# A change to a kernel

A Trainium2 kernel in raw Bass. Each change is traced through the code before it is run; then its result is given, and at the end why.

## The inputs

From the reference program:

~~~python
kernel_name = 'mk_flamingo_gated_d1_seqx_r8_e96fe5'
~~~

The reference program's inputs, by name, type and shape:

~~~text
x: float32 [16, 64, 512]
ctx_1024: float32 [16, 64, 128]
g_xattn: float32 [1]
g_ffn: float32 [1]
L0_xattn_Wq: float32 [64, 64]
L0_xattn_Wk: float32 [64, 64]
L0_xattn_Wv: float32 [64, 64]
L0_xattn_Wskip: float32 [64, 64]
L0_ffn_c1_w: float32 [16, 512]
L0_ffn_c2_w: float32 [1792, 16]
L0_ffn_w1: float32 [1792, 512]
L0_ffn_w2t: float32 [1792, 512]
~~~

## The kernel

This version passes the check below. Parts that the changes do not touch are left out, as marked.

~~~python
import concourse.bass as bass
from concourse import mybir
from contextlib import ExitStack
def flamingo_gated_layer(
    nc: bass.Bass,
    x: bass.AP,
    ctx: bass.AP,
    g_both: bass.AP,
    Wkq: bass.AP,
    WvsT: bass.AP,
    c1T: bass.AP,
    c2T8: bass.AP,
    w1T: bass.AP,
    w2: bass.AP,
    out: bass.AP,
):
    f32 = mybir.dt.float32
    f32r = mybir.dt.float32r
    bf16 = mybir.dt.bfloat16
    ALU = mybir.AluOpType
    ACT = mybir.ActivationFunctionType
    AX = mybir.AxisListType
    P = 128
    B, C, N = x.shape
    M = ctx.shape[2]
    R = c1T.shape[2]
    NF = w1T.shape[1]
    F = NF * P
    BLK = 32
    TILES = B * C // P
    PAIR = P // C
    ND = N // P
    NP = TILES // 2
    W = 2 * P
    STEPS = NF // 2
    GF = 4
    GROUPS = [(g, min(GF, NF - g)) for g in range(0, NF, GF)]
    NG = len(GROUPS)
    GW = GF * P
    FIRSTS = 4
    EARLY = 3
    EPS = 1e-5
    POOL_CHUNKS = tuple(range(8))
    POOL_BOTH = (2, 3)
# ... lines 45 to 47 left out
    with stack:
        def sb(name, shape, dt=f32):
            return stack.enter_context(nc.sbuf_tensor(name, shape, dt))
        def bank(name):
            return stack.enter_context(nc.psum_tensor(name, [P, 512], f32))
        def sem(name):
            return stack.enter_context(nc.semaphore(name))
        def sb_under(name, other, shape, dt=f32r):
            at = nc.sbuf_base
            made = sb(other, shape, dt)
            at = at + (-at) % 32
            words = shape[1] * shape[2] * (2 if dt == bf16 else 4) // 4
            return made, nc.alloc_sbuf_tensor_at(name, [P, words], f32, offset=at)
# ... lines 61 to 70 left out
        WT = sb("WT", [P, 2, 2, P], f32r)
        WT_hi, WT_lo = WT[:, :, 0, :], WT[:, :, 1, :]
        ident = sb("ident", [P, P])
        doubling = sb("doubling", [P, GW], bf16)
# ... lines 75 to 83 left out
        rows = sb("rows", [P, TILES, N])
# ... lines 85 to 108 left out
        mv2 = sb("mv2", [P, 2])
        rstd2 = sb("rstd2", [P, 1])
        xf = sb("xf", [P, N])
        xfT = sb("xfT", [P, 2, 2, ND, W], f32r)
# ... lines 113 to 120 left out
        HT_ps = [bank("HT0"), bank("HT1")]
        ffn_ps = [bank("ffn0"), bank("ffn1")]
        att_ps = [bank("att0"), bank("att1")]
        in_ps = [bank("in0"), bank("in1")]
        last_banks = [ffn_ps[1], att_ps[0]]
        other = xfT[:, 1, :, :, :].rearrange("p a d w -> p (a d w)")
        def up_of(t):
            return centred if t == 1 else up
        def ctx_parts(t):
            return ctx_tile1 if t == 1 else ctx_std
        def ctx_hi(t):
            return ctx_parts(t)[:, 0, :]
        def ctx_lo(t):
            return ctx_parts(t)[:, 1, :]
        def up_hi(t):
            return other[:, 0:N] if t == 1 else up_parts[:, 0, :]
        def up_lo(t):
            return other[:, N:2 * N] if t == 1 else up_parts[:, 1, :]
        def A_hi(t):
            return other[:, 2 * N:2 * N + 256] if t == 1 else A_parts[:, 0, :]
        def A_lo(t):
            return other[:, 2 * N + 256:3 * N] if t == 1 else A_parts[:, 1, :]
        def v_hi(t):
            return other[:, 3 * N:3 * N + 256] if t == 1 else v_parts[:, 0, :]
        def v_lo(t):
            return other[:, 3 * N + 256:4 * N] if t == 1 else v_parts[:, 1, :]
        def probs(t):
            flat_p = h[:].rearrange("p s w -> p (s w)") if t == 1 else probs_std[:]
            return flat_p.rearrange("p (j b m) -> p j b m", j=ND, b=PAIR)
        def PT_hi(t):
            flat_p = hT_hi[:].rearrange("p s w -> p (s w)") if t == 1 else PT_parts[:, 0, :]
            return flat_p.rearrange("p (s b n) -> p s b n", s=2, b=PAIR)
        def PT_lo(t):
            flat_p = hT_lo[:].rearrange("p s w -> p (s w)") if t == 1 else PT_parts[:, 1, :]
            return flat_p.rearrange("p (s b n) -> p s b n", s=2, b=PAIR)
        def e_ps(t, half):
            return ffn_ps[half] if t == 1 else att_ps[half]
        def AV_ps(t):
            return in_ps[1] if t == 1 else att_ps[0]
        def v_ps(t):
            return in_ps[0][:, 2 * M:4 * M] if t == 0 else AV_ps(t)[:, 2 * M:4 * M]
        def xattn_ps(t):
            return e_ps(t, 0)
        def xf_ps(t):
            return HT_ps[0] if t == 0 else e_ps(t, 1)
        def t_ps(t):
            return in_ps[t % 2]
        def HT_bank(m):
            return ffn_ps[m - 2] if m in (2, 3) else HT_ps[m % 2]
        s_x = [sem("x0_in"), sem("x1_in"), sem("x23_in"), sem("xrest_in")]
        s_Wkq = sem("Wk_Wq_in")
        s_WT = sem("Wv_Wskip_in")
        s_c1 = sem("c1_in")
        s_c2 = [sem("c2_first_in"), sem("c2_rest_in")]
        s_g = sem("gates_in")
        s_ctx = [sem("ctx01_in"), sem("ctxrest_in")]
        s_w1 = [sem(f"w1_{n}_in") for n in range(STEPS)]
        s_w2 = [sem(f"w2_{n}_in") for n in range(STEPS)]
        s_first = [sem(f"first{n}_turned") for n in range(FIRSTS)]
        s_out = sem("out_written")
# ... lines 181 to 225 left out
        AV_lo_ready = sem("AV_lo_ready")
# ... lines 227 to 235 left out
        x2_ready = sem("x2_ready")
# ... lines 237 to 240 left out
        xf_ready = sem("xf_ready")
        xf_turned = sem("xf_turned")
        xfT_hi_ready = sem("xfT_hi_ready")
        xfT_lo_ready = sem("xfT_lo_ready")
# ... lines 245 to 252 left out
        relu_ready = sem("relu_ready")
        h_ready = sem("h_ready")
        hT_hi_ready = sem("hT_hi_ready")
        hT_lo_ready = sem("hT_lo_ready")
        down_done = sem("down_done")
        ffn_done = sem("ffn_done")
        out_ready = sem("out_ready")
        CONSTS = 4
        PARTS = 5
        def flat(ap):
            return ap.rearrange("p a b -> p (a b)")
        def choice(t, g):
            return (t // 2 * NG + g) * 2 + t % 2
        def step(p, s):
            return p * STEPS + s
        def dve_chunks(k):
            return sum(1 for j in range(k + 1) if j not in POOL_CHUNKS)
        def pool_chunks(k):
            return sum(1 for j in range(k + 1) if j in POOL_CHUNKS)
        def act_chunks(k):
            return sum(1 for j in range(k + 1) if j not in POOL_BOTH)
        def three_passes(ps, lhs_hi, lhs_lo, rhs_hi, rhs_lo, start=True, stop=True):
            nc.tensor.matmul(ps, lhs_hi, rhs_hi, start=start, stop=False)
            nc.tensor.matmul(ps, lhs_hi, rhs_lo, start=False, stop=False)
            return nc.tensor.matmul(ps, lhs_lo, rhs_hi, start=False, stop=stop)
        def A_block(part, b):
            return part[b * C:(b + 1) * C, b * M:(b + 1) * M]
        def v_blocks(part):
            return part.rearrange("p (k c) -> p k c", c=C)[:, 0:2 * PAIR:PAIR + 1, :]
        def v_of(ps):
            return ps.rearrange("p (b c) -> p b c", b=PAIR)
        def group_cols(g):
            return slice(GROUPS[g][0] * P, (GROUPS[g][0] + GROUPS[g][1]) * P)
        block = stack.enter_context(nc.Block())
        @block.sync
        def _(sp):
            def load_w1(n):
                sp.dma_start(w1_raw[:, 2 * n:2 * n + 2, :], w1T[:, 2 * n:2 * n + 2, :]).then_inc(s_w1[n], 16)
            sp.dma_start(rows[:, 0, :], x_rows[:, 0, :]).then_inc(s_x[0], 16)
            sp.dma_start(ctx_all[:, 0:2, :], ctx[:, 0:2, :]).then_inc(s_ctx[0], 16)
            sp.dma_start(rows[:, 1, :], x_rows[:, 1, :]).then_inc(s_x[1], 16)
            load_w1(0)
            sp.dma_start(c1_raw[:], c1T).then_inc(s_c1, 16)
            load_w1(1)
            sp.dma_start(c2_raw[:, 0:GW], c2T8[:, 0:GW]).then_inc(s_c2[0], 16)
            load_w1(2)
            load_w1(3)
            sp.dma_start(c2_raw[:, GW:], c2T8[:, GW:]).then_inc(s_c2[1], 16)
            sp.dma_start(ctx_all[:, 2:, :], ctx[:, 2:, :]).then_inc(s_ctx[1], 16)
            sp.dma_start(rows[:, 2:4, :], x_rows[:, 2:4, :]).then_inc(s_x[2], 16)
            load_w1(4)
            load_w1(5)
            load_w1(6)
            for n in range(STEPS):
                sp.dma_start(w2_raw[:, 2 * n:2 * n + 2, :], w2[:, 2 * n:2 * n + 2, :]).then_inc(s_w2[n], 16)
            sp.dma_start(rows[:, 4:, :], x_rows[:, 4:, :]).then_inc(s_x[3], 16)
            def turn_first(t, g):
                n = choice(t, g)
                k0, chunks = GROUPS[g]
                sp.wait_ge(first_ready, n + 1)
                if t >= 2:
                    sp.wait_ge(h_ready, step(t // 2 - 1, (k0 + chunks) // 2 - 1) + 1)
                i = t % 2
                sp.dma_start(firstT[:, k0:k0 + chunks, i * P:(i + 1) * P], first[:, n % FIRSTS, 0:chunks * P],
                             transpose=True).then_inc(s_first[n % FIRSTS], 16)
            def store(t):
                sp.wait_ge(out_ready, t + 1)
                sp.dma_start(out_rows[:, t, :], rows[:, t, :]).then_inc(s_out, 16)
            turn_first(0, 0)
            turn_first(1, 0)
            for p in range(NP):
                a, b = 2 * p, 2 * p + 1
                for g in range(1, NG):
                    turn_first(a, g)
                    turn_first(b, g)
                if p < NP - 1:
                    turn_first(a + 2, 0)
                    turn_first(b + 2, 0)
                    store(a)
                    store(b)
            store(TILES - 2)
            parts = len(last_banks)
            for n in range(parts):
                sp.wait_ge(out_ready, TILES + n)
                cs = slice(n * N // parts, (n + 1) * N // parts)
                sp.dma_start(out_rows[:, TILES - 1, cs], rows[:, TILES - 1, cs]).then_inc(s_out, 16)
            sp.wait_ge(s_out, 16 * (TILES - 1 + parts))
        @block.gpsimd
        def _(pool):
# ... lines 342 to 350 left out
            def x_rstd_step(t):
                pool.wait_ge(x_var_ready, t + 1)
                nc.gpsimd.tensor_tensor(x_rstd[:, t:t + 1], x_var[:, t:t + 1], minus_half[:], ALU.pow).then_inc(x_rstd_ready, 1)
            def mean1(t):
                pool.wait_ge(x_sum_ready, t - EARLY + 1)
                nc.gpsimd.tensor_tensor(neg_mean[:], x_sum[:], minus_over_n[:], ALU.mult).then_inc(neg_mean_ready, 1)
            def rstd1_step(t):
                n = t - EARLY + 1
                pool.wait_ge(square_sum_ready, n)
                nc.gpsimd.tensor_tensor(var_eps[:], square_sum[:], over_n[:], ALU.mult).then_inc(var1_ready, 1)
                pool.wait_ge(var1_ready, n * 2 - 1)
                nc.gpsimd.tensor_tensor(var_eps[:], var_eps[:], eps[:], ALU.add).then_inc(var1_ready, 1)
                pool.wait_ge(var1_ready, n * 2)
                nc.gpsimd.tensor_tensor(rstd1[:], var_eps[:], minus_half[:], ALU.pow).then_inc(rstd1_ready, 1)
            def ctx_low(t):
                pool.wait_ge(ctx_hi_ready, t + 1)
                nc.gpsimd.tensor_tensor(ctx_lo(t), ctx_all[:, t, :], ctx_hi(t).bitcast(f32), ALU.subtract).then_inc(ctx_lo_ready, 1)
            def WT_low():
                pool.wait_ge(WT_hi_ready, 1)
                nc.gpsimd.tensor_tensor(WT_lo, WT_raw[:], WT_hi.bitcast(f32), ALU.subtract).then_inc(WT_lo_ready, 1)
            def rstd2_step(t):
                pool.wait_ge(var2_ready, t + 1)
                nc.gpsimd.tensor_tensor(rstd2[:], var2[:], minus_half[:], ALU.pow).then_inc(rstd2_ready, 1)
            def up_low(t):
                pool.wait_ge(up_hi_ready, t + 1)
                nc.gpsimd.tensor_tensor(up_lo(t), up_of(t)[:], up_hi(t).bitcast(f32), ALU.subtract).then_inc(up_lo_ready, 1)
            def normalise(t, half):
                pool.wait_ge(inv_sum_ready, t * 2 + half + 1)
                js = slice(half * ND // 2, (half + 1) * ND // 2)
                cols = slice(half * ND * PAIR // 2, (half + 1) * ND * PAIR // 2)
                pr = probs(t)[:, js, :, :].rearrange("p j b m -> p (j b) m")
                nc.gpsimd.tensor_tensor(pr, pr, inv_sum[:, t % 2, cols].unsqueeze(2).to_broadcast([P, ND * PAIR // 2, M]),
                                        ALU.mult).then_inc(probs_ready, 1)
            def w1_high(k):
                pool.wait_ge(s_w1[k // 2], 16)
                nc.gpsimd.tensor_copy(w1T_hi[:, k, :], w1_raw[:, k, :]).then_inc(w1_pool_hi_ready, 1)
            def w1_low(k):
                if k in POOL_BOTH:
                    pool.wait_ge(w1_pool_hi_ready, POOL_BOTH.index(k) + 1)
                else:
                    pool.wait_ge(w1_hi_ready, act_chunks(k))
                nc.gpsimd.tensor_tensor(w1T_lo[:, k, :], w1_raw[:, k, :], w1T_hi[:, k, :].bitcast(f32), ALU.subtract
                                        ).then_inc(w1_pool_lo_ready, 1)
            def c1_low():
                pool.wait_ge(c1_hi_ready, 1)
                nc.gpsimd.tensor_tensor(c1T_parts[:, :, :, 1, :], c1_raw[:].unsqueeze(2).to_broadcast([P, ND, P // 2 // R, R]),
                                        c1T_parts[:, :, :, 0, :].bitcast(f32), ALU.subtract).then_inc(c1_lo_ready, 1)
            def c2_low(g):
                pool.wait_ge(c2_hi_ready, g + 1)
                rs, cs = slice(0, 2 * R), group_cols(g)
                nc.gpsimd.tensor_tensor(c2T[rs, cs], c2_raw[rs, cs], c2T[rs, cs].bitcast(f32), ALU.subtract).then_inc(c2_ready, 1)
            def w2_low(k):
                pool.wait_ge(w2_hi_ready, k + 1)
                nc.gpsimd.tensor_tensor(w2_lo[:, k, :], w2_raw[:, k, :], w2_hi[:, k, :].bitcast(f32), ALU.subtract
                                        ).then_inc(w2_lo_ready, 1)
            def hT_low(p, s):
                m = step(p, s)
                pool.wait_ge(hT_hi_ready, m + 1)
                nc.gpsimd.tensor_tensor(hT_lo[:, m % 2, :], h[:, m % 2, :], hT_hi[:, m % 2, :].bitcast(f32), ALU.subtract
                                        ).then_inc(hT_lo_ready, 1)
            def identity():
                nc.gpsimd.memset(ident[:], 0.0).then_inc(zeroed, 1)
                pool.wait_ge(zeroed, 1)
                nc.gpsimd.affine_select(out=ident[:], in_=ident[:], compare_op=ALU.not_equal, fill=1.0, base=0,
                                        pattern=[[-1, P]], channel_multiplier=1).then_inc(ident_ready, 1)
            def zero_t():
                nc.gpsimd.memset(t_parts[:].bitcast(f32), 0.0).then_inc(parts_zeroed, 1)
# ... lines 418 to 515 left out
        def _(act):
# ... lines 517 to 519 left out
            def mean(t):
                if t == EARLY:
                    act.wait_ge(up_lo_ready, 1)
                    act.wait_ge(s_x[2], 16)
                else:
                    act.wait_ge(up_ready, t - EARLY)
                if t == 4:
                    act.wait_ge(s_x[3], 16)
                nc.scalar.activation(centred[:], rows[:, t, :], ACT.Copy, accum_out=x_sum[:]).then_inc(x_sum_ready, 1)
            def centre(t):
                n = t - EARLY + 1
                act.wait_ge(neg_mean_ready, n)
                nc.scalar.activation(centred[:], centred[:], ACT.Identity, bias=neg_mean[:]).then_inc(centred_ready, 1)
                act.wait_ge(centred_ready, n)
                act.wait_ge(up_lo_ready, t - 1)
                nc.scalar.activation(up[:], centred[:], ACT.Square, accum_out=square_sum[:]).then_inc(square_sum_ready, 1)
            def norm1(t):
                n = t - EARLY + 1
                act.wait_ge(rstd1_ready, n)
                nc.scalar.activation(up[:], centred[:], ACT.Copy, scale=rstd1[:]).then_inc(up_ready, 1)
            def up_high(t):
                if t < EARLY:
                    act.wait_ge(x_up_ready, t + 1)
                else:
                    act.wait_ge(up_ready, t - EARLY + 1)
                if t >= 2:
                    act.wait_ge(xattn_done, 1 if t == 2 else t)
                nc.scalar.activation(up_hi(t), up_of(t)[:], ACT.Copy).then_inc(up_hi_ready, 1)
            def ctx_high(t):
                act.wait_ge(s_ctx[0 if t < 2 else 1], 16)
                if t >= 2:
                    act.wait_ge(AV_done, 1 if t == 2 else t)
                nc.scalar.activation(ctx_hi(t), ctx_all[:, t, :], ACT.Copy).then_inc(ctx_hi_ready, 1)
            def A_high(t):
                for b in range(PAIR):
                    last = nc.scalar.activation(A_block(A_hi(t), b), AV_ps(t)[b * C:(b + 1) * C, 0:M], ACT.Copy)
                return last
            def v_high(t):
                nc.scalar.activation(v_blocks(v_hi(t)), v_of(v_ps(t)[:, 0:M]), ACT.Copy).then_inc(AV_hi_ready, 1)
            def AV_high(t):
                act.wait_ge(AV_done, t + 1)
                A_high(t)
                v_high(t)
            def exps(t, half):
                act.wait_ge(neg_max_ready, t * 2 + half + 1)
                for jj in range(ND // 2):
                    for b in range(PAIR):
                        j = half * ND // 2 + jj
                        col = j * PAIR + b
                        at = (jj * PAIR + b) * M
                        last = nc.scalar.activation(probs(t)[:, j, b, :], e_ps(t, half)[:, at:at + M], ACT.Exp,
                                                    bias=neg_max[:, t % 2, col:col + 1], accum_out=row_sum[:, t % 2, col:col + 1])
                last.then_inc(exp_ready, 1)
            def PT_high(t, half):
                act.wait_ge(probs_turned, t * 2 + half + 1)
                nc.scalar.activation(flat(PT_hi(t)[:, half, :, :]), e_ps(t, half)[:], ACT.Copy).then_inc(PT_hi_ready, 1)
            def xfT_high(t):
                act.wait_ge(xf_turned, t + 1)
                nc.scalar.activation(xfT[:, t // 2 % 2, 0, :, t % 2 * P:(t % 2 + 1) * P],
                                     xf_ps(t)[:].rearrange("p (d f) -> p d f", d=ND), ACT.Copy).then_inc(xfT_hi_ready, 1)
            def t_high(t):
                act.wait_ge(t_done, t + 1)
                if t == 0:
                    act.wait_ge(parts_zeroed, PARTS)
                nc.scalar.activation(t_parts[0:3 * P // 4, t % 4, :], t_ps(t)[0:3 * P // 4, 0:P], ACT.Copy)
                nc.scalar.activation(t_parts[3 * P // 4:, t % 4, :], t_ps(t)[3 * P // 4:, P:2 * P], ACT.Copy).then_inc(t_hi_ready, 1)
            def relu(p, s):
                m = step(p, s)
                act.wait_ge(HT_done, m + 1)
                nc.scalar.activation(HT_bank(m)[:], HT_bank(m)[:], ACT.Relu).then_inc(relu_ready, 1)
            def hT_high(p, s):
                m = step(p, s)
                act.wait_ge(h_ready, m + 1)
                if m >= 2 and (m - 1) % STEPS:
                    act.wait_ge(down_done, m - 1 - (m - 1) // STEPS)
                elif m >= 2:
                    act.wait_ge(ffn_done, 2 * ((m - 1) // STEPS))
                nc.scalar.activation(hT_hi[:, m % 2, :], h[:, m % 2, :], ACT.Copy).then_inc(hT_hi_ready, 1)
            def w1_high(k):
                act.wait_ge(s_w1[k // 2], 16)
                nc.scalar.activation(w1T_hi[:, k, :], w1_raw[:, k, :], ACT.Copy).then_inc(w1_hi_ready, 1)
            def w2_high(k):
                act.wait_ge(s_w2[k // 2], 16)
                nc.scalar.activation(w2_hi[:, k, :], w2_raw[:, k, :], ACT.Copy).then_inc(w2_hi_ready, 1)
            def c2_high(g):
                act.wait_ge(s_c2[0 if g == 0 else 1], 16)
                nc.scalar.activation(c2T[:, group_cols(g)], c2_raw[:, group_cols(g)], ACT.Copy).then_inc(c2_hi_ready, 1)
            def tanh_table():
                act.wait_ge(consts_ready, 1)
                nc.scalar.activation(tanh_g[:, 0:1], eps[:], ACT.Tanh).then_inc(tanh_ready, 1)
            def tanh_gates():
                act.wait_ge(s_g, 16)
                act.wait_ge(tanh_ready, 1)
                nc.scalar.activation(tanh_g[:], gates[:], ACT.Tanh).then_inc(tanh_ready, 1)
            def G_high():
                act.wait_ge(wprod_ready, 1)
                nc.scalar.activation(G_hi[:], HT_ps[0][:, 0:P], ACT.Copy, scale=float(C) ** -0.5).then_inc(G_hi_ready, 1)
            def WT_high():
                act.wait_ge(s_WT, 16)
                nc.scalar.activation(WT_hi, WT_raw[:], ACT.Copy).then_inc(WT_hi_ready, 1)
            def A0_high():
                act.wait_ge(parts_zeroed, PARTS - 1)
                act.wait_ge(A0_done, 1)
                A_high(0).then_inc(A0_hi_ready, 1)
            def v0_high():
                act.wait_ge(AV_done, 1)
                v_high(0)
            def c1_high():
                act.wait_ge(s_c1, 16)
                nc.scalar.activation(c1T_parts[:, :, :, 0, :], c1_raw[:].unsqueeze(2).to_broadcast([P, ND, P // 2 // R, R]), ACT.Copy
                                     ).then_inc(c1_hi_ready, 1)
# ... lines 631 to 645 left out
            exps(0, 0)
            exps(0, 1)
            exps(1, 0)
            PT_high(0, 0)
            exps(1, 1)
            PT_high(0, 1)
            PT_high(1, 0)
            w1_high(4)
            c2_high(1)
            ctx_high(2)
            PT_high(1, 1)
            w1_high(5)
            w2_high(0)
            w2_high(1)
            w2_high(2)
            xfT_high(0)
            w1_high(6)
            w1_high(7)
            w1_high(8)
            xfT_high(1)
            t_high(0)
            AV_high(2)
            up_high(2)
            t_high(1)
            exps(2, 0)
            exps(2, 1)
            relu(0, 0)
            w2_high(3)
            c2_high(2)
            ctx_high(3)
            w1_high(9)
            relu(0, 1)
            w1_high(10)
            w2_high(4)
            PT_high(2, 0)
# ... lines 681 to 785 left out
        def _(dve):
            nc.vector.memset(doubling[:], 2.0).then_inc(doubling_ready, 1)
            dve.wait_ge(doubling_ready, 1)
            nc.vector.memset(doubling[:].rearrange("p (b i) -> p b i", i=BLK)[:, :, 0:1], 0.0).then_inc(doubling_ready, 1)
            def x_stats_step(t):
                dve.wait_ge(s_x[t], 16)
                nc.vector.bn_stats(x_stats[:, t, :], rows[:, t, :]).then_inc(x_stats_ready, 1)
                dve.wait_ge(x_stats_ready, t + 1)
                nc.vector.bn_aggr(x_mv[:, t, :], x_stats[:, t, :]).then_inc(x_mv_ready, 1)
                dve.wait_ge(x_mv_ready, t + 1)
                nc.vector.tensor_tensor(x_var[:, t:t + 1], x_mv[:, t, 1:2], eps[:], ALU.add).then_inc(x_var_ready, 1)
            def x_up(t):
                dve.wait_ge(x_rstd_ready, t + 1)
                if t == 2:
                    dve.wait_ge(up0_lo_ready, 1)
                nc.vector.tensor_scalar(up_of(t)[:], rows[:, t, :], x_mv[:, t, 0:1], x_rstd[:, t:t + 1], ALU.subtract, ALU.mult
                                        ).then_inc(x_up_ready, 1)
            def A_rest(t):
                for b in range(PAIR):
                    last = nc.vector.tensor_tensor(A_block(A_lo(t), b), AV_ps(t)[b * C:(b + 1) * C, 0:M],
                                                   A_block(A_hi(t), b).bitcast(f32), ALU.subtract)
                return last
            def v_rest(t):
                return nc.vector.tensor_tensor(v_blocks(v_lo(t)), v_of(v_ps(t)[:, 0:M]), v_blocks(v_hi(t)).bitcast(f32),
                                               ALU.subtract)
            def AV_low(t):
                dve.wait_ge(AV_hi_ready, t + 1)
                A_rest(t)
                if t == 1:
                    v_rest(t).then_inc(AV_lo_ready, 1)
                    return
                v_rest(t).then_inc(AV_rest_ready, 1)
                dve.wait_ge(AV_rest_ready, t - 1)
                for b in range(PAIR):
                    lo = A_block(A_lo(t), b)
                    nc.vector.tensor_tensor(lo, AV_ps(t)[b * C:(b + 1) * C, M:2 * M], lo.bitcast(f32), ALU.add)
                lo = v_blocks(v_lo(t))
                nc.vector.tensor_tensor(lo, v_of(v_ps(t)[:, M:2 * M]), lo.bitcast(f32), ALU.add).then_inc(AV_lo_ready, 1)
            def row_max(t, half):
                w = ND * PAIR // 2
                dve.wait_ge(energy_done, t * 2 + half + 1)
                nc.vector.tensor_reduce(neg_max[:, t % 2, half * w:(half + 1) * w], e_ps(t, half)[:].rearrange("p (k m) -> p k m", m=M),
                                        AX.X, ALU.max, negate=True).then_inc(neg_max_ready, 1)
            def inv_sums(t, half):
                w = ND * PAIR // 2
                dve.wait_ge(exp_ready, t * 2 + half + 1)
                nc.vector.reciprocal(inv_sum[:, t % 2, half * w:(half + 1) * w], row_sum[:, t % 2, half * w:(half + 1) * w]
                                     ).then_inc(inv_sum_ready, 1)
            def PT_low(t, half):
                dve.wait_ge(PT_hi_ready, t * 2 + half + 1)
                nc.vector.tensor_tensor(flat(PT_lo(t)[:, half, :, :]), e_ps(t, half)[:], flat(PT_hi(t)[:, half, :, :]).bitcast(f32),
                                        ALU.subtract).then_inc(PT_lo_ready, 1)
            def x2_step(t):
                dve.wait_ge(xattn_done, t + 1)
                if t == 0:
                    dve.wait_ge(tanh_ready, 2)
                nc.vector.scalar_tensor_tensor(rows[:, t, :], xattn_ps(t)[:], tanh_g[:, 0:1], rows[:, t, :], ALU.mult, ALU.add
                                               ).then_inc(x2_ready, 1)
                dve.wait_ge(x2_ready, t + 1)
                nc.vector.bn_stats(stats2[:], rows[:, t, :]).then_inc(stats2_ready, 1)
                dve.wait_ge(stats2_ready, t + 1)
                nc.vector.bn_aggr(mv2[:], stats2[:]).then_inc(mv2_ready, 1)
                dve.wait_ge(mv2_ready, t + 1)
                nc.vector.tensor_tensor(var2[:], mv2[:, 1:2], eps[:], ALU.add).then_inc(var2_ready, 1)
            def xf_step(t):
                dve.wait_ge(rstd2_ready, t + 1)
                if t:
                    dve.wait_ge(xf_turned, t)
                nc.vector.tensor_scalar(xf[:], rows[:, t, :], mv2[:, 0:1], rstd2[:], ALU.subtract, ALU.mult).then_inc(xf_ready, 1)
            def xfT_low(t):
                dve.wait_ge(xfT_hi_ready, t + 1)
                cs = slice(t % 2 * P, (t % 2 + 1) * P)
                nc.vector.tensor_tensor(xfT[:, t // 2 % 2, 1, :, cs], xf_ps(t)[:].rearrange("p (d f) -> p d f", d=ND),
                                        xfT[:, t // 2 % 2, 0, :, cs].bitcast(f32), ALU.subtract).then_inc(xfT_lo_ready, 1)
            def t_low(t):
                dve.wait_ge(t_hi_ready, t + 1)
                rs = slice(P // 2, 3 * P // 4)
                nc.vector.tensor_tensor(t_parts[rs, t % 4, :], t_ps(t)[rs, 0:P], t_parts[rs, t % 4, :].bitcast(f32), ALU.subtract
                                        ).then_inc(t_lo_ready, 1)
            def w1_low(k):
                dve.wait_ge(w1_hi_ready, act_chunks(k))
                nc.vector.tensor_tensor(w1T_lo[:, k, :], w1_raw[:, k, :], w1T_hi[:, k, :].bitcast(f32), ALU.subtract
                                        ).then_inc(w1_lo_ready, 1)
            def find_max(t, g):
                w = GROUPS[g][1] * P
                n = choice(t, g)
                dve.wait_ge(inter_done, n + 1)
                if n >= 2:
                    dve.wait_ge(is_max_ready, n - 1)
                blocks = in_ps[n % 2][:, 0:w].rearrange("p (b i) -> p b i", i=BLK)
                maxima = blk_max[:, n % 2, 0:w // BLK]
                nc.vector.tensor_reduce(maxima, blocks, AX.X, ALU.max).then_inc(blk_max_ready, 1)
                dve.wait_ge(blk_max_ready, n + 1)
                nc.vector.tensor_tensor(blocks, blocks, maxima.unsqueeze(2).to_broadcast([P, w // BLK, BLK]),
                                        ALU.is_equal).then_inc(is_max_ready, 1)
            def scan(t, g):
                w = GROUPS[g][1] * P
                n = choice(t, g)
                dve.wait_ge(is_max_ready, n + 1)
                if n >= FIRSTS:
                    dve.wait_ge(s_first[n % FIRSTS], 16 * (n // FIRSTS))
                nc.vector.tensor_tensor_scan(first[:, n % FIRSTS, 0:w], doubling[:, 0:w], in_ps[n % 2][:, 0:w], 0.0,
                                             ALU.mult, ALU.add).then_inc(first_ready, 1)
            def choose(t, g):
                find_max(t, g)
                scan(t, g)
            def mask(p, s):
                m = step(p, s)
                for t in (2 * p, 2 * p + 1):
                    n = choice(t, 2 * s // GF)
                    dve.wait_ge(s_first[n % FIRSTS], 16 * (n // FIRSTS + 1))
                dve.wait_ge(relu_ready, m + 1)
                if m >= 2:
                    dve.wait_ge(hT_lo_ready, m - 1)
                nc.vector.scalar_tensor_tensor(h[:, m % 2, :], flat(firstT[:, 2 * s:2 * s + 2, :]), 1.0, HT_bank(m)[:],
                                               ALU.is_equal, ALU.mult).then_inc(h_ready, 1)
            def result(t):
                banks = last_banks if t == TILES - 1 else ffn_ps[t % 2:t % 2 + 1]
                for n, bank in enumerate(banks):
                    dve.wait_ge(ffn_done, t + n + 1)
                    cs = slice(n * N // len(banks), (n + 1) * N // len(banks))
                    nc.vector.scalar_tensor_tensor(rows[:, t, cs], bank[:, cs], tanh_g[:, 1:2], rows[:, t, cs],
                                                   ALU.mult, ALU.add).then_inc(out_ready, 1)
            def G_low():
                dve.wait_ge(G_hi_ready, 1)
                nc.vector.scalar_tensor_tensor(G_lo[:], HT_ps[0][:, 0:P], float(C) ** -0.5, G_hi[:].bitcast(f32),
                                               ALU.mult, ALU.subtract).then_inc(G_lo_ready, 1)
            def ctx0_low():
                dve.wait_ge(ctx_hi_ready, 1)
                nc.vector.tensor_tensor(ctx_lo(0), ctx_all[:, 0, :], ctx_hi(0).bitcast(f32), ALU.subtract).then_inc(ctx0_lo_ready, 1)
            def A0_low():
                dve.wait_ge(parts_zeroed, PARTS - 1)
                dve.wait_ge(A0_hi_ready, 1)
                A_rest(0).then_inc(A0_lo_ready, 1)
            def up0_low():
                dve.wait_ge(up_hi_ready, 1)
                nc.vector.tensor_tensor(up_lo(0), up[:], up_hi(0).bitcast(f32), ALU.subtract).then_inc(up0_lo_ready, 1)
            def v0_low():
                dve.wait_ge(AV_hi_ready, 1)
                v_rest(0).then_inc(AV_lo_ready, 1)
            dve.wait_ge(consts_ready, CONSTS)
            x_stats_step(0)
# ... lines 928 to 936 left out
            row_max(0, 0)
            row_max(0, 1)
            row_max(1, 0)
            row_max(1, 1)
            inv_sums(0, 0)
            inv_sums(0, 1)
            inv_sums(1, 0)
            PT_low(0, 0)
            inv_sums(1, 1)
            PT_low(0, 1)
            PT_low(1, 0)
            x_stats_step(2)
            x_up(2)
            x2_step(0)
            PT_low(1, 1)
            xf_step(0)
            x2_step(1)
            xfT_low(0)
            xf_step(1)
            w1_low(8)
            xfT_low(1)
            t_low(0)
            AV_low(2)
            find_max(0, 0)
            t_low(1)
            scan(0, 0)
            row_max(2, 0)
            row_max(2, 1)
            choose(1, 0)
            inv_sums(2, 0)
            inv_sums(2, 1)
            choose(0, 1)
            mask(0, 0)
            mask(0, 1)
            PT_low(2, 0)
            PT_low(2, 1)
# ... lines 973 to 1014 left out
            for p in range(1, NP):
# ... lines 1016 to 1060 left out
                if p < NP - 1:
                    xfT_low(b)
                if a + 2 < TILES:
                    AV_low(a + 2)
                if p < NP - 1:
                    t_low(b)
                    scan(a, 0)
                    find_max(b, 0)
                    scan(b, 0)
                    result(2 * p)
                if a + 2 < TILES:
                    row_max(a + 2, 0)
                    row_max(a + 2, 1)
                if p < NP - 1:
                    result(2 * p + 1)
            result(TILES - 2)
            result(TILES - 1)
        @block.tensor
        def _(pe):
            def keep_busy(n):
                for _ in range(n):
                    nc.tensor.matmul(HT_ps[1][:], doubling[:, 0:P], doubling[:], start=True, stop=True)
            def AV(t):
                pe.wait_ge(ctx_lo_ready, t)
                if t == 2:
                    pe.wait_ge(x2_ready, 1)
                elif t > 2:
                    pe.wait_ge(x2_ready, t)
                ps = AV_ps(t)
                if t == 1:
                    three_passes(ps[:, 0:M], G_hi[:], G_lo[:], ctx_hi(t), ctx_lo(t))
                    three_passes(v_ps(t)[:, 0:M], ctx_hi(t), ctx_lo(t), WT_hi[:, 0, :], WT_lo[:, 0, :]).then_inc(AV_done, 1)
                    return
                nc.tensor.matmul(ps[:, 0:2 * M], G_hi[:], flat(ctx_parts(t)[:]), start=True, stop=False)
                nc.tensor.matmul(ps[:, 0:M], G_lo[:], ctx_hi(t), start=False, stop=True)
                nc.tensor.matmul(v_ps(t), ctx_hi(t), flat(WT[:, 0, :, :]), start=True, stop=False)
                nc.tensor.matmul(v_ps(t)[:, 0:M], ctx_lo(t), WT_hi[:, 0, :], start=False, stop=True).then_inc(AV_done, 1)
            def energy(t):
                if t == 0:
                    pe.wait_ge(A0_lo_ready, 1)
                    pe.wait_ge(up0_lo_ready, 1)
                else:
                    pe.wait_ge(AV_lo_ready, t + 1)
                    pe.wait_ge(up_lo_ready, t)
                if t > 2:
                    pe.wait_ge(xfT_lo_ready, t)
                for j in range(ND):
                    js = slice(j * P, (j + 1) * P)
                    cs = slice(j % 2 * PAIR * M, (j % 2 + 1) * PAIR * M)
                    last = three_passes(e_ps(t, j // 2)[:, cs], up_hi(t)[:, js], up_lo(t)[:, js], A_hi(t), A_lo(t))
                    if j % 2:
                        last.then_inc(energy_done, 1)
            def turn_probs(t, half):
                if t == 0:
                    pe.wait_ge(ident_ready, 1)
                pe.wait_ge(probs_ready, t * 2 + half + 1)
                for b in range(PAIR):
                    for jj in range(ND // 2):
                        at = (b * ND // 2 + jj) * P
                        last = nc.tensor.transpose(e_ps(t, half)[:, at:at + P], probs(t)[:, half * ND // 2 + jj, b, :], ident[:])
                last.then_inc(probs_turned, 1)
            def xattn(t):
                ps = xattn_ps(t)[:]
                pe.wait_ge(PT_lo_ready, t * 2 + 1)
                three_passes(ps, WT_hi[:, 1, :], WT_lo[:, 1, :], up_hi(t), up_lo(t), True, False)
                pe.wait_ge(PT_hi_ready, t * 2 + 2)
                if t == 0:
                    pe.wait_ge(AV_lo_ready, 1)
                for b in range(PAIR):
                    vs = slice(PAIR * b * C, PAIR * (b + 1) * C)
                    nc.tensor.matmul(ps, v_hi(t)[:, vs], PT_hi(t)[:, :, b, :], start=False, stop=False)
                    nc.tensor.matmul(ps, v_lo(t)[:, vs], PT_hi(t)[:, :, b, :], start=False, stop=False)
                pe.wait_ge(PT_lo_ready, t * 2 + 2)
                for b in range(PAIR):
                    vs = slice(PAIR * b * C, PAIR * (b + 1) * C)
                    last = nc.tensor.matmul(ps, v_hi(t)[:, vs], PT_lo(t)[:, :, b, :], start=False, stop=b == PAIR - 1)
                last.then_inc(xattn_done, 1)
            def turn_xf(t):
                pe.wait_ge(xf_ready, t + 1)
                for d in range(ND):
                    last = nc.tensor.transpose(xf_ps(t)[:, d * P:(d + 1) * P], xf[:, d * P:(d + 1) * P], ident[:])
                last.then_inc(xf_turned, 1)
            def low_rank(t):
                pe.wait_ge(xfT_lo_ready, t + 1)
                if t == 0:
                    pe.wait_ge(c1_lo_ready, 1)
                    pe.wait_ge(AV_lo_ready, 1)
                elif t == 1:
                    pe.wait_ge(AV_lo_ready, 2)
                else:
                    pe.wait_ge(first_ready, choice(t - 2, 2 + t % 2) + 1)
                for d in range(ND):
                    last = nc.tensor.matmul(t_ps(t)[:, 0:2 * P], c1T_parts[:, d, :, :, :].rearrange("p a s r -> p (a s r)"),
                                            xfT[:, t // 2 % 2, :, d, t % 2 * P:(t % 2 + 1) * P], start=d == 0, stop=d == ND - 1)
                last.then_inc(t_done, 1)
            def inter(t, g):
                k0, n = GROUPS[g]
                c = choice(t, g)
                if g == 0:
                    pe.wait_ge(t_lo_ready, t + 1)
                if t < 2:
                    pe.wait_ge(c2_ready, g + 1)
                if g == NG - 1 and t % 2 == 0 and t + 2 < TILES:
                    pe.wait_ge(t_lo_ready, t + 3)
                if c >= 2:
                    pe.wait_ge(first_ready, c - 1)
                nc.tensor.matmul(in_ps[c % 2][:, 0:n * P], t_parts[:, t % 4, :], c2T[:, k0 * P:(k0 + n) * P],
                                 start=True, stop=True).then_inc(inter_done, 1)
            def w1_wait(k):
                if k in POOL_CHUNKS:
                    pe.wait_ge(w1_pool_lo_ready, pool_chunks(k))
                else:
                    pe.wait_ge(w1_lo_ready, dve_chunks(k))
            def HT_bank_wait(m):
                if m == 2:
                    pe.wait_ge(x2_ready, 2)
                elif m == 3:
                    pe.wait_ge(xfT_lo_ready, 2)
                elif m in (4, 5):
                    pe.wait_ge(h_ready, m - 3)
                elif m > 5:
                    pe.wait_ge(h_ready, m - 1)
            def HT(p, s):
                m = step(p, s)
                if s == 0:
                    pe.wait_ge(xfT_lo_ready, 2 * p + 2)
                HT_bank_wait(m)
                for c in range(2):
                    k = 2 * s + c
                    if p == 0:
                        w1_wait(k)
                    ps = HT_bank(m)[:, c * W:(c + 1) * W]
                    for d in range(ND):
                        ds = slice(d * P, (d + 1) * P)
                        last = three_passes(ps, w1T_hi[:, k, ds], w1T_lo[:, k, ds], xfT[:, p % 2, 0, d, :], xfT[:, p % 2, 1, d, :],
                                            d == 0, d == ND - 1)
                last.then_inc(HT_done, 1)
            def down(p, s):
                m = step(p, s)
                pe.wait_ge(hT_lo_ready, m + 1)
                if p == 0:
                    pe.wait_ge(w2_lo_ready, 2 * s + 2)
                if s == 0:
# ... lines 1204 to 1207 left out
                    if p == NP - 1:
                        pe.wait_ge(x2_ready, TILES)
                for i in range(2):
                    banks = last_banks if 2 * p + i == TILES - 1 else ffn_ps[i:i + 1]
                    for n, bank in enumerate(banks):
# ... lines 1213 to 1217 left out
                        if s == STEPS - 1:
                            last.then_inc(ffn_done, 1)
                    if s < STEPS - 1 and i == 1:
                        last.then_inc(down_done, 1)
            def G_product():
                pe.wait_ge(s_Wkq, 16)
                nc.tensor.matmul(HT_ps[0][:, 0:P], Wkq_raw[:, 0, :], Wkq_raw[:, 1, :], start=True, stop=True).then_inc(wprod_ready, 1)
            def A0():
                pe.wait_ge(ctx0_lo_ready, 1)
                pe.wait_ge(G_lo_ready, 1)
                three_passes(att_ps[0][:, 0:M], G_hi[:], G_lo[:], ctx_hi(0), ctx_lo(0)).then_inc(A0_done, 1)
            def v0():
                pe.wait_ge(WT_lo_ready, 1)
                three_passes(v_ps(0)[:, 0:M], ctx_hi(0), ctx_lo(0), WT_hi[:, 0, :], WT_lo[:, 0, :]).then_inc(AV_done, 1)
            pe.wait_ge(doubling_ready, 2)
            keep_busy(6)
            G_product()
            keep_busy(3)
            A0()
            keep_busy(2)
            v0()
            AV(1)
            energy(0)
            energy(1)
            keep_busy(4)
            keep_busy(5)
            turn_probs(0, 0)
            keep_busy(4)
            turn_probs(0, 1)
            turn_probs(1, 0)
            xattn(0)
            turn_probs(1, 1)
            xattn(1)
            turn_xf(0)
            keep_busy(4)
            keep_busy(4)
            keep_busy(4)
            turn_xf(1)
            low_rank(0)
            AV(2)
            low_rank(1)
            inter(0, 0)
            HT(0, 0)
            energy(2)
            inter(1, 0)
            inter(0, 1)
            HT(0, 1)
            HT(0, 2)
            inter(1, 1)
            turn_probs(2, 0)
            turn_probs(2, 1)
            HT(0, 3)
            xattn(2)
# ... lines 1271 to 1350 left out
def kernel(**inputs):
# ... lines 1352 to 1354 left out
    P = 128
# ... lines 1356 to 1359 left out
    C, N, F = x.shape[1], x.shape[2], w1.shape[0]
    def two_blocks(first, second):
        out = np.zeros((P, 2, P), first.dtype)
        for b in range(P // C):
            out[b * C:(b + 1) * C, 0, b * C:(b + 1) * C] = first
            out[b * C:(b + 1) * C, 1, b * C:(b + 1) * C] = second
        return out
    laid = {
# ... lines 1368 to 1373 left out
        "c2T8": np.tile(c2.T, (P // c2.shape[1], 1)),
# ... lines 1375 to 1379 left out
    for name, value in laid.items():
        a = np.ascontiguousarray(value)
        arrays[f"in_{name}"] = a
        args.append(nc.dram_tensor(f"in_{name}", a.shape, mybir.dt.from_np(a.dtype), kind="ExternalInput").ap())
    args.append(nc.dram_tensor("out", x.shape, mybir.dt.from_np(x.dtype), kind="ExternalOutput").ap())
# ... lines 1385 to 1388 left out
~~~

## The check

Each version is built for the chip and then run in the instruction-level simulator with its race detector on. The run must end, and the outputs must be finite and agree with the reference within bounds. A version can fail by a data race, a semaphore race, a deadlock, NaN or inf, wrong values, a read of memory that it has not written, or a refusal by the build. The simulator fills memory that was never written with NaN and refuses most reads of bytes that still belong to an earlier tile.

## Change 1, to the kernel above

~~~diff
--- before.py
+++ after.py
@@ -161,8 +161,12 @@
             return in_ps[0][:, 2 * M:4 * M] if t == 0 else AV_ps(t)[:, 2 * M:4 * M]
         def xattn_ps(t):
             return e_ps(t, 0)
-        def xf_ps(t):
-            return HT_ps[0] if t == 0 else e_ps(t, 1)
+        def xf_ps(t, half=None):
+            if t == 0:
+                return HT_ps[half]
+            if t == 1:
+                return ffn_ps[1 - half]
+            return e_ps(t, 1)
         def t_ps(t):
             return in_ps[t % 2]
         def HT_bank(m):
@@ -265,6 +269,15 @@
             return (t // 2 * NG + g) * 2 + t % 2
         def step(p, s):
             return p * STEPS + s
+        def xf_count(t):
+            return t + 1 + min(t + 1, 2)
+        def xf_parts(t, half):
+            return range(ND) if half is None else range(half * ND // 2, (half + 1) * ND // 2)
+        def xf_after(t, half):
+            return xf_count(t) - (half == 0)
+        def xf_cols(t, half):
+            ds = xf_parts(t, half)
+            return slice(ds[0] * P, (ds[-1] + 1) * P)
         def dve_chunks(k):
             return sum(1 for j in range(k + 1) if j not in POOL_CHUNKS)
         def pool_chunks(k):
@@ -573,10 +586,12 @@
             def PT_high(t, half):
                 act.wait_ge(probs_turned, t * 2 + half + 1)
                 nc.scalar.activation(flat(PT_hi(t)[:, half, :, :]), e_ps(t, half)[:], ACT.Copy).then_inc(PT_hi_ready, 1)
-            def xfT_high(t):
-                act.wait_ge(xf_turned, t + 1)
-                nc.scalar.activation(xfT[:, t // 2 % 2, 0, :, t % 2 * P:(t % 2 + 1) * P],
-                                     xf_ps(t)[:].rearrange("p (d f) -> p d f", d=ND), ACT.Copy).then_inc(xfT_hi_ready, 1)
+            def xfT_high(t, half=None):
+                act.wait_ge(xf_turned, xf_after(t, half))
+                ds = xf_parts(t, half)
+                ds = slice(ds[0], ds[-1] + 1)
+                nc.scalar.activation(xfT[:, t // 2 % 2, 0, ds, t % 2 * P:(t % 2 + 1) * P],
+                                     xf_ps(t, half)[:].rearrange("p (d f) -> p d f", d=ND)[:, ds, :], ACT.Copy).then_inc(xfT_hi_ready, 1)
             def t_high(t):
                 act.wait_ge(t_done, t + 1)
                 if t == 0:
@@ -658,11 +673,13 @@
             w2_high(0)
             w2_high(1)
             w2_high(2)
-            xfT_high(0)
+            xfT_high(0, 0)
+            xfT_high(0, 1)
             w1_high(6)
             w1_high(7)
             w1_high(8)
-            xfT_high(1)
+            xfT_high(1, 0)
+            xfT_high(1, 1)
             t_high(0)
             AV_high(2)
             up_high(2)
@@ -847,16 +864,19 @@
                 nc.vector.bn_aggr(mv2[:], stats2[:]).then_inc(mv2_ready, 1)
                 dve.wait_ge(mv2_ready, t + 1)
                 nc.vector.tensor_tensor(var2[:], mv2[:, 1:2], eps[:], ALU.add).then_inc(var2_ready, 1)
-            def xf_step(t):
+            def xf_step(t, half=None):
                 dve.wait_ge(rstd2_ready, t + 1)
                 if t:
-                    dve.wait_ge(xf_turned, t)
-                nc.vector.tensor_scalar(xf[:], rows[:, t, :], mv2[:, 0:1], rstd2[:], ALU.subtract, ALU.mult).then_inc(xf_ready, 1)
-            def xfT_low(t):
-                dve.wait_ge(xfT_hi_ready, t + 1)
+                    dve.wait_ge(xf_turned, xf_count(t - 1))
+                cs = xf_cols(t, half)
+                nc.vector.tensor_scalar(xf[:, cs], rows[:, t, cs], mv2[:, 0:1], rstd2[:], ALU.subtract, ALU.mult).then_inc(xf_ready, 1)
+            def xfT_low(t, half=None):
+                dve.wait_ge(xfT_hi_ready, xf_after(t, half))
                 cs = slice(t % 2 * P, (t % 2 + 1) * P)
-                nc.vector.tensor_tensor(xfT[:, t // 2 % 2, 1, :, cs], xf_ps(t)[:].rearrange("p (d f) -> p d f", d=ND),
-                                        xfT[:, t // 2 % 2, 0, :, cs].bitcast(f32), ALU.subtract).then_inc(xfT_lo_ready, 1)
+                ds = xf_parts(t, half)
+                ds = slice(ds[0], ds[-1] + 1)
+                nc.vector.tensor_tensor(xfT[:, t // 2 % 2, 1, ds, cs], xf_ps(t, half)[:].rearrange("p (d f) -> p d f", d=ND)[:, ds, :],
+                                        xfT[:, t // 2 % 2, 0, ds, cs].bitcast(f32), ALU.subtract).then_inc(xfT_lo_ready, 1)
             def t_low(t):
                 dve.wait_ge(t_hi_ready, t + 1)
                 rs = slice(P // 2, 3 * P // 4)
@@ -949,12 +969,16 @@
             x_up(2)
             x2_step(0)
             PT_low(1, 1)
-            xf_step(0)
+            xf_step(0, 0)
+            xf_step(0, 1)
             x2_step(1)
-            xfT_low(0)
-            xf_step(1)
+            xfT_low(0, 0)
+            xfT_low(0, 1)
+            xf_step(1, 0)
+            xf_step(1, 1)
             w1_low(8)
-            xfT_low(1)
+            xfT_low(1, 0)
+            xfT_low(1, 1)
             t_low(0)
             AV_low(2)
             find_max(0, 0)
@@ -1077,9 +1101,11 @@
             result(TILES - 1)
         @block.tensor
         def _(pe):
-            def keep_busy(n):
+            def keep_busy(n, late=False):
+                if late:
+                    pe.wait_ge(AV_lo_ready, 2)
                 for _ in range(n):
-                    nc.tensor.matmul(HT_ps[1][:], doubling[:, 0:P], doubling[:], start=True, stop=True)
+                    nc.tensor.matmul((in_ps[1] if late else HT_ps[1])[:], doubling[:, 0:P], doubling[:], start=True, stop=True)
             def AV(t):
                 pe.wait_ge(ctx_lo_ready, t)
                 if t == 2:
@@ -1103,7 +1129,7 @@
                     pe.wait_ge(AV_lo_ready, t + 1)
                     pe.wait_ge(up_lo_ready, t)
                 if t > 2:
-                    pe.wait_ge(xfT_lo_ready, t)
+                    pe.wait_ge(xfT_lo_ready, xf_count(t - 1))
                 for j in range(ND):
                     js = slice(j * P, (j + 1) * P)
                     cs = slice(j % 2 * PAIR * M, (j % 2 + 1) * PAIR * M)
@@ -1135,13 +1161,13 @@
                     vs = slice(PAIR * b * C, PAIR * (b + 1) * C)
                     last = nc.tensor.matmul(ps, v_hi(t)[:, vs], PT_lo(t)[:, :, b, :], start=False, stop=b == PAIR - 1)
                 last.then_inc(xattn_done, 1)
-            def turn_xf(t):
-                pe.wait_ge(xf_ready, t + 1)
-                for d in range(ND):
-                    last = nc.tensor.transpose(xf_ps(t)[:, d * P:(d + 1) * P], xf[:, d * P:(d + 1) * P], ident[:])
+            def turn_xf(t, half=None):
+                pe.wait_ge(xf_ready, xf_after(t, half))
+                for d in xf_parts(t, half):
+                    last = nc.tensor.transpose(xf_ps(t, half)[:, d * P:(d + 1) * P], xf[:, d * P:(d + 1) * P], ident[:])
                 last.then_inc(xf_turned, 1)
             def low_rank(t):
-                pe.wait_ge(xfT_lo_ready, t + 1)
+                pe.wait_ge(xfT_lo_ready, xf_count(t))
                 if t == 0:
                     pe.wait_ge(c1_lo_ready, 1)
                     pe.wait_ge(AV_lo_ready, 1)
@@ -1172,10 +1198,8 @@
                 else:
                     pe.wait_ge(w1_lo_ready, dve_chunks(k))
             def HT_bank_wait(m):
-                if m == 2:
-                    pe.wait_ge(x2_ready, 2)
-                elif m == 3:
-                    pe.wait_ge(xfT_lo_ready, 2)
+                if m in (2, 3):
+                    pe.wait_ge(xfT_lo_ready, xf_count(1))
                 elif m in (4, 5):
                     pe.wait_ge(h_ready, m - 3)
                 elif m > 5:
@@ -1183,7 +1207,7 @@
             def HT(p, s):
                 m = step(p, s)
                 if s == 0:
-                    pe.wait_ge(xfT_lo_ready, 2 * p + 2)
+                    pe.wait_ge(xfT_lo_ready, xf_count(2 * p + 1))
                 HT_bank_wait(m)
                 for c in range(2):
                     k = 2 * s + c
@@ -1248,11 +1272,13 @@
             xattn(0)
             turn_probs(1, 1)
             xattn(1)
-            turn_xf(0)
-            keep_busy(4)
-            keep_busy(4)
-            keep_busy(4)
-            turn_xf(1)
+            turn_xf(0, 0)
+            turn_xf(0, 1)
+            keep_busy(4, True)
+            keep_busy(4, True)
+            keep_busy(4, True)
+            turn_xf(1, 0)
+            turn_xf(1, 1)
             low_rank(0)
             AV(2)
             low_rank(1)
~~~

### Trace

1. Hunks in order.
 - `xf_ps(t, half=None)`: t=0 gives `HT_ps[half]`, t=1 gives `ffn_ps[1 - half]`, later t keep `e_ps(t, 1)`.
 - New counters `xf_count`, `xf_parts`, `xf_after`, `xf_cols`.
 - ACT `xfT_high(t, half)`: wait on `xf_turned`, `ds` slice of `xfT` hi and of the bank, increments `xfT_hi_ready`.
 - ACT list: `xfT_high(0)` and `xfT_high(1)` become two calls each.
 - DVE `xf_step` and `xfT_low` by halves: `xf`, `rows`, `xfT` lo, `xf_ready`, `xfT_lo_ready`.
 - DVE list: four calls become eight.
 - PE `keep_busy(n, late)`: late adds `pe.wait_ge(AV_lo_ready, 2)` and writes `in_ps[1]`.
 - `energy`, `turn_xf`, `low_rank`, `HT_bank_wait`, `HT`: new thresholds.
 - PE list: `turn_xf` halves, three late `keep_busy(4, True)`.

2. Counter values. `xf_count(t) = t + 1 + min(t + 1, 2)` gives 2, 4, 5, 6 for t=0,1,2,3. `xf_after` gives (0,0)=1, (0,1)=2, (1,0)=3, (1,1)=4. For t=2 with `half=None`, `None == 0` is false, so 5. With two increments for each of tiles 0 and 1 and one for every later tile, these are the exact ordinals. This holds for all four semaphores `xf_ready`, `xf_turned`, `xfT_hi_ready`, `xfT_lo_ready`, since each function increments once per call.

3. Shapes. P=128 and each bank is 512 wide, so ND=4 from `"p (d f) -> p d f", d=ND` against 128-wide pieces. `xf_parts(t, 0)` is range(0, 2) and `xf_parts(t, 1)` is range(2, 4). `xf_cols` gives 0:256 and 256:512. `turn_xf(0, 1)` writes `HT_ps[1]` at 256:512, and `xfT_high(0, 1)` reads that bank with `[:, ds, :]`, ds = 2:4, the same columns. Is any unwritten column read? The reader's ds and the writer's d come from the same `xf_parts`, so no. For None, ds is 0:4 and the old form returns. The destination `xfT[:, 0, 0, ds, cols]` is [P, 2, 128], equal to the source.

4. Tile 0 on its banks. `HT_ps[0]` held the G product, read by `G_high` and `G_low`; PE passed `pe.wait_ge(G_lo_ready, 1)` in `A0` long before `turn_xf(0, 0)`, and `G_low` itself waited for `G_hi_ready`. `HT_ps[1]` was written only by earlier `keep_busy` matmuls. Could one of those land after the transposes? The Trainium skill's TensorE page states that matmuls start and complete in program order, and a transpose is a matmul with transpose mode, so the bank ends with the transposes. Old code placed `keep_busy` after `turn_xf(0)` in `HT_ps[1]`, which would now destroy half 1; those three calls now carry `True` and go elsewhere.

5. The late bank `in_ps[1]`. `AV_ps(1)` is `in_ps[1]`, and `v_ps(1)` is its upper part. ACT reads it in `AV_high(1)`; DVE reads it in `AV_low(1)`, ending with `v_rest(t).then_inc(AV_lo_ready, 1)`. Does count 2 prove both readers done? The two contributors are `v0_low` and `AV_low(1)`, both on DVE, and `AV_low(2)` cannot contribute earlier because it waits for `AV_hi_ready` 3, fed by `AV(2)`, which comes later on PE. So 2 means both finished, and ACT's reads lie behind `AV_hi_ready`. `energy(1)` had already waited for 2, so no new stall arises. The next user is `low_rank(1)`, with `start=d == 0`, on PE after it; `t_high(1)` waits for `t_done` 2. `in_ps[0]` is untouched. Operands are `doubling` in bf16, finite, 512 wide: the former legal shape.

6. Tile 1 on its banks. `turn_xf(1, 0)` writes `ffn_ps[1]` 0:256; `turn_xf(1, 1)` writes `ffn_ps[0]` 256:512. `ffn_ps[0]` is `xattn_ps(1)`, read by `x2_step(1)` on DVE. Can the transpose beat that read? PE waits for `xf_ready` 3; its increment comes from `xf_step(1, 0)`, which waits for `rstd2_ready` 2, fed by Pool after `var2_ready` 2, at the end of `x2_step(1)`'s waited chain. The read is complete. `ffn_ps[1]` was read by `PT_high(1, 1)` and `PT_low(1, 1)`; `xattn(1)` waited for `PT_lo_ready` 4 on PE. While ACT and DVE read half 0 in `ffn_ps[1]`, PE is in `ffn_ps[0]`: no shared bank. While ACT reads `HT_ps[0]`, PE writes `HT_ps[1]`: the same.

7. ACT against DVE in one bank. `xfT_low(0, 0)` waits for `xfT_hi_ready` 1, so ACT's read of `HT_ps[0]` has finished; ACT then reads `HT_ps[1]`. `xfT_low(0, 1)` waits for 2. For tile 1 the thresholds are 3 and 4. Each pair is ordered.

8. The `xf` buffer. `xf_step(0, 1)` writes 256:512 while PE may read 0:256: disjoint. `xf_step(1, 0)` waits for `xf_turned` 2, hence both tile 0 transposes have read. `xf_step(2)` waits for `xf_count(1)` = 4; a middle trip t=5 waits for `xf_count(4)` = 7, the ordinal of tile 4. `mv2` is rewritten by `x2_step(1)` after both halves of tile 0: does anything order the write behind the reads? That aggregate waits for `stats2_ready` 2, whose increment is on the `bn_stats` that follows both reads on DVE. `rstd2` for tile 1 is written by Pool after `var2_ready` 2, later still.

9. Reuse by `HT`. m=0 writes `HT_ps[0]` after `xfT_lo_ready` 4, which covers the tile 0 readers. m=1 writes `HT_ps[1]`: its new reader `xfT_low(0, 1)` is ordinal 2, covered by that same wait at s=0. m=2 writes `ffn_ps[0]`; the old `x2_ready` 2 would not cover `xfT_low(1, 1)`, and the new `pe.wait_ge(xfT_lo_ready, xf_count(1))` does. m=3 on `ffn_ps[1]` likewise. The dropped `x2_ready` wait is implied, as step 6 shows. For p=1, `HT` waits for `xf_count(3)` = 6, tile 3's ordinal.

10. Later waits. `energy(3)` writes `att_ps[1]`, which is `xf_ps(2)`, after `xf_count(2)` = 5. `low_rank(0)` waits for 2, `low_rank(1)` for 4. `other` overlays `xfT[:, 1]`; `xfT_high(2)` waits for `xf_turned` 5, which lies on PE after `xattn(1)`, the last reader of `up_hi(1)`.

11. Deadlock. DVE runs `xf_step(0, 0)`, `xf_step(0, 1)`, `x2_step(1)`. The last needs `xattn_done` 2, and PE reaches it with `PT_lo_ready` 4, already given by `PT_low(1, 1)`. PE `turn_xf(0, *)` needs `xf_ready` 1 and 2, both earlier on DVE. ACT `xfT_high(0, *)` follows. `xf_step(1, 0)` needs `xf_turned` 2; then PE's late matmuls and `turn_xf(1, *)` with 3 and 4; then ACT, `xfT_low(1, *)`, `low_rank(0)`. `t_low(0)` stands after `xfT_low(1, 1)`, so no cycle closes.

12. Semaphore races. Each of the four changed semaphores is incremented by one engine only in the printed lines, in order, with no clear. `down` at s=0 and the schedules for later tiles are partly left out; nothing is inferred from them.

13. Weighing. No fault was found. The riskiest new access is `turn_xf(1, 1)` into `ffn_ps[0]`, followed by `HT(0, 2)` in the same bank. It is closed by the `rstd2_ready` chain ahead of it and by `pe.wait_ge(xfT_lo_ready, xf_count(1))` behind it. The values computed are the old ones, in halves. The forecast is that the version passes.

Verdict before the run: it passes the check (chance of passing: 91 in 100).

### Result

The version passed the check.

## Why change 1 passed

A near version failed with a data race:

~~~text
PsumBankConflict: PSUM bank conflict (core 0): Activation READ(HT0) and the earlier PE WRITE(HT0) both use PSUM bank 0, partitions 0-31, and nothing orders them: the earlier instruction is PE instruction #99 and engine Activation is only synchronized with PE instructions through #97.
Prior Instruction I-1799 :  PE Matmult out=[dt.float32@HT0_set+384:[[512, 128], [1, 128]]] in=[dt.float32@ident_set:[[128, 128], [1, 128]], dt.float32@xf_set+384:[[512, 128], [1, 128]]] start_tensor_calc=True stop_tensor_calc=True is_transpose=True tile_size=(128, 128) tile_position=(0, 0)  update:S[xf_turned]++1
[cut]
~~~

From that version to this one (the hunks that bear on the fault; 3 others are left out):

~~~diff
--- before.py
+++ after.py
@@ -162,6 +162,10 @@
         def xattn_ps(t):
             return e_ps(t, 0)
-        def xf_ps(t):
-            return HT_ps[0] if t == 0 else e_ps(t, 1)
+        def xf_ps(t, half=None):
+            if t == 0:
+                return HT_ps[half]
+            if t == 1:
+                return ffn_ps[1 - half]
+            return e_ps(t, 1)
         def t_ps(t):
             return in_ps[t % 2]
@@ -588,5 +592,5 @@
                 ds = slice(ds[0], ds[-1] + 1)
                 nc.scalar.activation(xfT[:, t // 2 % 2, 0, ds, t % 2 * P:(t % 2 + 1) * P],
-                                     xf_ps(t)[:].rearrange("p (d f) -> p d f", d=ND)[:, ds, :], ACT.Copy).then_inc(xfT_hi_ready, 1)
+                                     xf_ps(t, half)[:].rearrange("p (d f) -> p d f", d=ND)[:, ds, :], ACT.Copy).then_inc(xfT_hi_ready, 1)
             def t_high(t):
                 act.wait_ge(t_done, t + 1)
@@ -872,5 +876,5 @@
                 ds = xf_parts(t, half)
                 ds = slice(ds[0], ds[-1] + 1)
-                nc.vector.tensor_tensor(xfT[:, t // 2 % 2, 1, ds, cs], xf_ps(t)[:].rearrange("p (d f) -> p d f", d=ND)[:, ds, :],
+                nc.vector.tensor_tensor(xfT[:, t // 2 % 2, 1, ds, cs], xf_ps(t, half)[:].rearrange("p (d f) -> p d f", d=ND)[:, ds, :],
                                         xfT[:, t // 2 % 2, 0, ds, cs].bitcast(f32), ALU.subtract).then_inc(xfT_lo_ready, 1)
             def t_low(t):
@@ -1159,5 +1165,5 @@
                 pe.wait_ge(xf_ready, xf_after(t, half))
                 for d in xf_parts(t, half):
-                    last = nc.tensor.transpose(xf_ps(t)[:, d * P:(d + 1) * P], xf[:, d * P:(d + 1) * P], ident[:])
+                    last = nc.tensor.transpose(xf_ps(t, half)[:, d * P:(d + 1) * P], xf[:, d * P:(d + 1) * P], ident[:])
                 last.then_inc(xf_turned, 1)
             def low_rank(t):
~~~

The change lets ACT start on tile 0 after two of four transposes: `xfT_high(0, 0)` waits only for `xf_turned` 1. PE can then still be transposing d = 2 and 3. This is safe because `xf_ps` returns `HT_ps[half]`, so ACT reads `HT_ps[0]` while PE writes `HT_ps[1]`. Tile 1 gets `ffn_ps[1 - half]` in the same way.

The near version kept both halves of tile 0 in HT0. Its message names the PE write at `HT0_set+384`, the d = 3 transpose, as #99, with ACT synchronized only through #97. The ACT read is likely `xfT_high(0, 0)`, since #97 would be the d = 1 transpose carrying the first increment. Its columns 0:256 never meet column 384.

The deciding rule is in the message, "both use PSUM bank 0, partitions 0-31", and the Trainium skill's PSUM page agrees: two engines collide per bank and quadrant even at disjoint columns. Before the split, one `xf_turned` increment after all four transposes protected the bank.

The new banks also need free space. The late `keep_busy` calls move to `in_ps[1]`, and `HT` must not write `ffn_ps[0]` at m = 2 before `xfT_low(1, 1)` has read it. The waits for `xf_count(1)` = 4 in `low_rank(1)` and at s = 0 in `HT(0, 0)`, both earlier on PE, already ensure this; the one in `HT_bank_wait` repeats it. Omitting either the move or these waits from this version was not run.

The trace in hindsight. The forecast was right. Steps 3, 4, 6 and 7 decided it: each half has its own bank, and PE, ACT and DVE are compared bank by bank. Steps 9 and 13 give the credit for m = 2 and m = 3 to the wrong wait: PE has already waited for `xfT_lo_ready` 4 in `low_rank(1)` and at s = 0 in `HT(0, 0)`, as step 9 itself says for m = 0, so the new wait in `HT_bank_wait` is redundant there. The order they claim does hold. Recounted, `xf_count` gives 2, 4, 5, 6 and `xf_after` gives 1, 2, 3, 4.

Step 5 rests on the `AV_high(1)` and `AV_low(1)` calls, whose place in the engine lists is left out. Step 12 names its own gap in `down` and the later schedules. The pass settles for the simulator that these left-out parts bring no race; it settles nothing about the chip.

To carry over. When one PSUM hand-off is split into halves with a signal each, check that the producer's second half is in another bank (or quadrant) than the consumer's first, since disjoint columns do not separate them. Then recheck every earlier and later user of the banks brought in.
